# A change to a kernel

A Trainium2 kernel in Tile. Each change is traced through the code before it is run; then its result is given, and at the end why.

## The inputs

From the reference program:

~~~python
kernel_name = 'mk_cond_resid_d1_seqx_r4_d36b50'
def setup_inputs(seed: int=0):
    np.random.seed(seed)
    _w = jnp.asarray
    def _rec_inputs():
        import jax
        import jax.numpy as jnp
        _rk = jax.random.key(seed)
        x = -0.0005207 + 1.001 * jax.random.normal(jax.random.fold_in(_rk, 1), (8, 512, 256), jnp.float32)
        _lenS = 512 - jax.random.randint(jax.random.fold_in(_rk, 7), (8,), 0, max(1, 512 // 4) + 1, jnp.int32)
        _lenS2 = 512 - jax.random.randint(jax.random.fold_in(_rk, 8), (8,), 0, max(1, 512 // 4) + 1, jnp.int32)
        fside_Bx8_0 = jax.random.uniform(jax.random.fold_in(_rk, 11), (8, 8), jnp.float32, 0.0, 0.556406)
        condB_sharedgateprob = jax.random.uniform(jax.random.fold_in(_rk, 12), (8,), jnp.float32, 0.0, 0.794948)
        return (x, fside_Bx8_0, condB_sharedgateprob)
    x, fside_Bx8_0, condB_sharedgateprob = _rec_inputs()
    def _L0_cond_setup():
        import jax, jax.numpy as jnp
        import numpy as np
        E, B, S, D, F = (8, 2, 256, 256, 1024)
        key = jax.random.key(seed)
        ks = jax.random.split(key, 9)
        sc_d = 1.0 / np.sqrt(D)
        sc_f = 1.0 / np.sqrt(F)
        hidden_states = jax.random.normal(ks[0], (B, S, D), dtype=jnp.float32)
        gating_probs = jax.nn.softmax(jax.random.normal(ks[1], (B, E), dtype=jnp.float32), axis=-1)
        shared_gate_prob = jax.nn.sigmoid(jax.random.normal(ks[2], (B, 1), dtype=jnp.float32))
        Wg = jax.random.normal(ks[3], (E, D, F), dtype=jnp.float32) * sc_d
        Wu = jax.random.normal(ks[4], (E, D, F), dtype=jnp.float32) * sc_d
        Wd = jax.random.normal(ks[5], (E, F, D), dtype=jnp.float32) * sc_f
        Sg = jax.random.normal(ks[6], (D, F), dtype=jnp.float32) * sc_d
        Su = jax.random.normal(ks[7], (D, F), dtype=jnp.float32) * sc_d
        Sd = jax.random.normal(ks[8], (F, D), dtype=jnp.float32) * sc_f
        return {'hidden_states': hidden_states, 'gating_probs': gating_probs, 'shared_gate_prob': shared_gate_prob, 'Wg': Wg, 'Wu': Wu, 'Wd': Wd, 'Sg': Sg, 'Su': Su, 'Sd': Sd}
    _L0_cond_all = _L0_cond_setup()
    _L0_cond_in = {k: v for k, v in _L0_cond_all.items() if k in ('Wg', 'Wu', 'Wd', 'Sg', 'Su', 'Sd')}
    del _L0_cond_all
    return {'x': x, 'fside_Bx8_0': fside_Bx8_0, 'condB_sharedgateprob': condB_sharedgateprob, 'L0_cond_Wg': _L0_cond_in['Wg'], 'L0_cond_Wu': _L0_cond_in['Wu'], 'L0_cond_Wd': _L0_cond_in['Wd'], 'L0_cond_Sg': _L0_cond_in['Sg'], 'L0_cond_Su': _L0_cond_in['Su'], 'L0_cond_Sd': _L0_cond_in['Sd']}
~~~

## The kernel

This version passes the check below.

~~~python
from contextlib import ExitStack
import concourse.bass as bass
import concourse.tile as tile
from concourse import mybir
from concourse.bass import ts
from concourse.masks import make_identity
from concourse._compat import with_exitstack
F32 = mybir.dt.float32
AF = mybir.ActivationFunctionType
ALU = mybir.AluOpType
PSUM = bass.MemoryType.PSUM
@with_exitstack
def kernel_body(
    ctx: ExitStack,
    tc: tile.TileContext,
    x: bass.AP,
    gates: bass.AP,
    shared_gate: bass.AP,
    Wg: bass.AP,
    Wu: bass.AP,
    Wd: bass.AP,
    Sg: bass.AP,
    Su: bass.AP,
    Sd: bass.AP,
    out: bass.AP,
):
    nc = tc.nc
    B, S, D = x.shape
    E, _, F = Wg.shape
    P = 128
    KD = D // P
    NF = F // P
    NT = S // P
    NE = E + 1
    const = ctx.enter_context(tc.tile_pool(name="const", bufs=1))
    big = ctx.enter_context(tc.tile_pool(name="big", bufs=1))
    wpool = ctx.enter_context(tc.tile_pool(name="w", bufs=2))
    hpool = ctx.enter_context(tc.tile_pool(name="h", bufs=2))
    work = ctx.enter_context(tc.tile_pool(name="work", bufs=3))
    io = ctx.enter_context(tc.tile_pool(name="io", bufs=3))
    ps_gu = ctx.enter_context(tc.tile_pool(name="ps_gu", bufs=2, space=PSUM))
    ps_o = ctx.enter_context(tc.tile_pool(name="ps_o", bufs=2, space=PSUM))
    ps_t = ctx.enter_context(tc.tile_pool(name="ps_t", bufs=2, space=PSUM))
    ident = const.tile([P, P], F32, name="ident")
    make_identity(nc, ident)
    xT = [big.tile([P, KD, S], F32, tag=f"xT{b}", name=f"xT{b}") for b in range(B)]
    acc = [big.tile([P, KD, S], F32, tag=f"acc{b}", name=f"acc{b}") for b in range(B)]
    def load_x(b):
        xin = io.tile([P, NT, D], F32, tag="xin", name=f"xin{b}")
        nc.sync.dma_start(xin, x[b].rearrange("(p t) d -> p t d", t=NT))
        return xin
    def transpose_x(b, xin):
        for k in range(KD):
            pt = ps_t.tile([P, S], F32, tag="pt", name=f"ptx{b}_{k}")
            for t in range(NT):
                nc.tensor.transpose(pt[:, ts(t, P)], xin[:, t, ts(k, P)], ident)
            nc.vector.tensor_copy(xT[b][:, k, :], pt)
    def load_w(e):
        sg, su, sd = (Wg[e], Wu[e], Wd[e]) if e < E else (Sg, Su, Sd)
        wg = wpool.tile([P, KD, F], F32, tag="wg", name=f"wg{e}")
        wu = wpool.tile([P, KD, F], F32, tag="wu", name=f"wu{e}")
        wd = wpool.tile([P, NF, D], F32, tag="wd", name=f"wd{e}")
        n = 4 if e == 0 else 1
        for i in range(n):
            for t, s in ((wg, sg), (wu, su)):
                nc.sync.dma_start(
                    t[:, :, ts(i, F // n)],
                    s[:, ts(i, F // n)].rearrange("(k p) f -> p k f", p=P),
                )
        nc.sync.dma_start(wd, sd.rearrange("(f p) d -> p f d", p=P))
        return wg, wu, wd
    xins = {0: load_x(0)}
    weights = {0: load_w(0)}
    gt = const.tile([P, B, E], F32, name="gt")
    nc.scalar.dma_start(
        gt.rearrange("p b e -> p (b e)"),
        gates.rearrange("b e -> (b e)").partition_broadcast(P),
    )
    sgt = const.tile([P, B], F32, name="sgt")
    nc.scalar.dma_start(sgt, shared_gate.partition_broadcast(P))
    rest = const.tile([P, B], F32, name="rest")
    nc.vector.tensor_scalar(rest, sgt, -1.0, 1.0, ALU.mult, ALU.add)
    coef = const.tile([P, NE, B], F32, name="coef")
    for e in range(E):
        nc.vector.tensor_mul(coef[:, e, :], gt[:, :, e], rest)
    nc.vector.tensor_copy(coef[:, E, :], sgt)
    def gate_up(e, b):
        wg, wu, _ = weights[e]
        hT = hpool.tile([P, NF, S], F32, tag="hT", name=f"hT{e}_{b}")
        for f in range(NF):
            pg = ps_gu.tile([P, S], F32, tag="pg", name=f"pg{e}_{b}_{f}")
            pu = ps_gu.tile([P, S], F32, tag="pu", name=f"pu{e}_{b}_{f}")
            for ps, w in ((pg, wg), (pu, wu)):
                for k in range(KD):
                    nc.tensor.matmul(
                        ps,
                        w[:, k, ts(f, P)],
                        xT[b][:, k, :],
                        start=(k == 0),
                        stop=(k == KD - 1),
                    )
            g = work.tile([P, S], F32, tag="g", name=f"g{e}_{b}_{f}")
            nc.scalar.activation(g, pg, AF.Silu)
            nc.vector.tensor_mul(hT[:, f, :], g, pu)
        return hT
    def down(e, b, hT):
        wd = weights[e][2]
        for k in range(KD):
            po = ps_o.tile([P, S], F32, tag="po", name=f"po{e}_{b}_{k}")
            for f in range(NF):
                nc.tensor.matmul(
                    po,
                    wd[:, f, ts(k, P)],
                    hT[:, f, :],
                    start=(f == 0),
                    stop=(f == NF - 1),
                )
            before = xT[b] if e == 0 else acc[b]
            nc.vector.scalar_tensor_tensor(
                acc[b][:, k, :],
                po,
                coef[:, e, b : b + 1],
                before[:, k, :],
                ALU.mult,
                ALU.add,
            )
    def store(b):
        ob = io.tile([P, NT, D], F32, tag="ob", name=f"ob{b}")
        for k in range(KD):
            pt = ps_t.tile([P, S], F32, tag="pt", name=f"pto{b}_{k}")
            for t in range(NT):
                nc.tensor.transpose(pt[:, ts(t, P)], acc[b][:, k, ts(t, P)], ident)
            nc.vector.tensor_copy(
                ob[:, :, ts(k, P)], pt.rearrange("p (t q) -> p t q", t=NT)
            )
        nc.sync.dma_start(out[b].rearrange("(p t) d -> p t d", t=NT), ob)
    units = [(e, b) for e in range(NE) for b in range(B)]
    hs = {}
    for i in range(len(units) + 2):
        if i < len(units):
            e, b = units[i]
            if e == 0:
                transpose_x(b, xins.pop(b))
                if b + 1 < B:
                    xins[b + 1] = load_x(b + 1)
            hs[i] = gate_up(e, b)
        if 1 <= i <= len(units):
            down(*units[i - 1], hs.pop(i - 1))
        if i >= 2 and units[i - 2][0] == NE - 1:
            store(units[i - 2][1])
        if i < len(units) and b == 0 and e + 1 < NE:
            weights.pop(e - 1, None)
            weights[e + 1] = load_w(e + 1)
_INS = [
    "x",
    "fside_Bx8_0",
    "condB_sharedgateprob",
    "L0_cond_Wg",
    "L0_cond_Wu",
    "L0_cond_Wd",
    "L0_cond_Sg",
    "L0_cond_Su",
    "L0_cond_Sd",
]
_OUTS = [((8, 512, 256), "float32")]
def kernel(**inputs):
    import numpy as _np
    import concourse.bacc as _bacc
    import concourse.tile as _tile
    from concourse import mybir as _mybir
    from concourse.bass_utils import run_bass_kernel_spmd as _run
    nc = _bacc.Bacc("TRN2", target_bir_lowering=False, num_devices=1)
    arrays, args = {}, []
    for name in _INS:
        a = _np.ascontiguousarray(inputs[name])
        arrays[f"in_{name}_dram"] = a
        args.append(nc.dram_tensor(f"in_{name}_dram", a.shape, _mybir.dt.from_np(a.dtype), kind="ExternalInput").ap())
    for i, (shape, dtype) in enumerate(_OUTS):
        dt = _mybir.dt.from_np(_np.dtype(dtype))
        args.append(nc.dram_tensor(f"out_{i}_dram", shape, dt, kind="ExternalOutput").ap())
    with _tile.TileContext(nc) as tc:
        kernel_body(tc, *args)
    r = _run(nc, [arrays], core_ids=[0])
    got = tuple(r.results[0][f"out_{i}_dram"] for i in range(len(_OUTS)))
    return got[0]
~~~

## The check

Each version is built for the chip and then run in the instruction-level simulator with its race detector on. The run must end, and the outputs must be finite and agree with the reference within bounds. A version can fail by a data race, a semaphore race, a deadlock, NaN or inf, wrong values, a read of memory that it has not written, or a refusal by the build. The simulator fills memory that was never written with NaN and refuses most reads of bytes that still belong to an earlier tile. Tile gives a tile its slot at its first write; tiles of one tag take their slots in the order in which the code first writes them, while other ready work may be reordered; a deadlock over slots is found when the kernel is built.

## Change 1, to the kernel above

~~~diff
--- before.py
+++ after.py
@@ -28,49 +28,41 @@
     B, S, D = x.shape
     E, _, F = Wg.shape
     P = 128
-    KD = D // P
-    NF = F // P
     NT = S // P
     NE = E + 1
+    NI = 4
+    GRP = F // (NI * P)
+    NH = B // NI
+    CI = (0.0, 1.0, -1.0, 2.0)
+    PAIRS = ((1, 0), (3, 2), (0, 2), (3, 0), (1, 2), (3, 1))
+    ZBANK = 2
     const = ctx.enter_context(tc.tile_pool(name="const", bufs=1))
-    big = ctx.enter_context(tc.tile_pool(name="big", bufs=1))
-    wpool = ctx.enter_context(tc.tile_pool(name="w", bufs=2))
-    hpool = ctx.enter_context(tc.tile_pool(name="h", bufs=2))
-    work = ctx.enter_context(tc.tile_pool(name="work", bufs=3))
-    io = ctx.enter_context(tc.tile_pool(name="io", bufs=3))
-    ps_gu = ctx.enter_context(tc.tile_pool(name="ps_gu", bufs=2, space=PSUM))
+    wpool = ctx.enter_context(tc.tile_pool(name="w", bufs=5))
+    atpool = ctx.enter_context(tc.tile_pool(name="at", bufs=3))
+    upool = ctx.enter_context(tc.tile_pool(name="u", bufs=3))
+    xpool = ctx.enter_context(tc.tile_pool(name="xp", bufs=4))
+    vpool = ctx.enter_context(tc.tile_pool(name="v", bufs=3))
+    bpool = ctx.enter_context(tc.tile_pool(name="b", bufs=2))
+    ppool = ctx.enter_context(tc.tile_pool(name="p", bufs=16))
+    hapool = ctx.enter_context(tc.tile_pool(name="ha", bufs=10))
+    hbpool = ctx.enter_context(tc.tile_pool(name="hb", bufs=13))
+    tpool = ctx.enter_context(tc.tile_pool(name="t", bufs=6))
+    apool = ctx.enter_context(tc.tile_pool(name="ap", bufs=1))
+    zpool = ctx.enter_context(tc.tile_pool(name="z", bufs=6))
+    spool = ctx.enter_context(tc.tile_pool(name="s", bufs=4))
+    dpool = ctx.enter_context(tc.tile_pool(name="d", bufs=3))
+    iopool = ctx.enter_context(tc.tile_pool(name="io", bufs=2))
+    dram = ctx.enter_context(
+        tc.tile_pool(name="dram", bufs=1, space=bass.MemoryType.DRAM)
+    )
+    ps_g = ctx.enter_context(tc.tile_pool(name="ps_g", bufs=3, space=PSUM))
     ps_o = ctx.enter_context(tc.tile_pool(name="ps_o", bufs=2, space=PSUM))
-    ps_t = ctx.enter_context(tc.tile_pool(name="ps_t", bufs=2, space=PSUM))
     ident = const.tile([P, P], F32, name="ident")
     make_identity(nc, ident)
-    xT = [big.tile([P, KD, S], F32, tag=f"xT{b}", name=f"xT{b}") for b in range(B)]
-    acc = [big.tile([P, KD, S], F32, tag=f"acc{b}", name=f"acc{b}") for b in range(B)]
-    def load_x(b):
-        xin = io.tile([P, NT, D], F32, tag="xin", name=f"xin{b}")
-        nc.sync.dma_start(xin, x[b].rearrange("(p t) d -> p t d", t=NT))
-        return xin
-    def transpose_x(b, xin):
-        for k in range(KD):
-            pt = ps_t.tile([P, S], F32, tag="pt", name=f"ptx{b}_{k}")
-            for t in range(NT):
-                nc.tensor.transpose(pt[:, ts(t, P)], xin[:, t, ts(k, P)], ident)
-            nc.vector.tensor_copy(xT[b][:, k, :], pt)
-    def load_w(e):
-        sg, su, sd = (Wg[e], Wu[e], Wd[e]) if e < E else (Sg, Su, Sd)
-        wg = wpool.tile([P, KD, F], F32, tag="wg", name=f"wg{e}")
-        wu = wpool.tile([P, KD, F], F32, tag="wu", name=f"wu{e}")
-        wd = wpool.tile([P, NF, D], F32, tag="wd", name=f"wd{e}")
-        n = 4 if e == 0 else 1
-        for i in range(n):
-            for t, s in ((wg, sg), (wu, su)):
-                nc.sync.dma_start(
-                    t[:, :, ts(i, F // n)],
-                    s[:, ts(i, F // n)].rearrange("(k p) f -> p k f", p=P),
-                )
-        nc.sync.dma_start(wd, sd.rearrange("(f p) d -> p f d", p=P))
-        return wg, wu, wd
-    xins = {0: load_x(0)}
-    weights = {0: load_w(0)}
+    gp = nc.gpsimd
+    ve = nc.vector
+    def weights(e):
+        return (Wg[e], Wu[e], Wd[e]) if e < E else (Sg, Su, Sd)
     gt = const.tile([P, B, E], F32, name="gt")
     nc.scalar.dma_start(
         gt.rearrange("p b e -> p (b e)"),
@@ -79,78 +71,396 @@
     sgt = const.tile([P, B], F32, name="sgt")
     nc.scalar.dma_start(sgt, shared_gate.partition_broadcast(P))
     rest = const.tile([P, B], F32, name="rest")
-    nc.vector.tensor_scalar(rest, sgt, -1.0, 1.0, ALU.mult, ALU.add)
+    ve.tensor_scalar(rest, sgt, -1.0, 1.0, ALU.mult, ALU.add)
     coef = const.tile([P, NE, B], F32, name="coef")
     for e in range(E):
-        nc.vector.tensor_mul(coef[:, e, :], gt[:, :, e], rest)
-    nc.vector.tensor_copy(coef[:, E, :], sgt)
-    def gate_up(e, b):
-        wg, wu, _ = weights[e]
-        hT = hpool.tile([P, NF, S], F32, tag="hT", name=f"hT{e}_{b}")
-        for f in range(NF):
-            pg = ps_gu.tile([P, S], F32, tag="pg", name=f"pg{e}_{b}_{f}")
-            pu = ps_gu.tile([P, S], F32, tag="pu", name=f"pu{e}_{b}_{f}")
-            for ps, w in ((pg, wg), (pu, wu)):
-                for k in range(KD):
+        ve.tensor_mul(coef[:, e, :], gt[:, :, e], rest)
+    ve.tensor_copy(coef[:, E, :], sgt)
+    scratch = {}
+    xhub = {}
+    def load_rows(pool, tag, b, name):
+        rows = []
+        for c in range(2):
+            t = pool.tile([P, 2, D], F32, tag=tag, name=f"{name}{b}_{c}")
+            nc.sync.dma_start(
+                t, x[b].rearrange("(p t) d -> p t d", t=NT)[:, 2 * c : 2 * c + 2, :]
+            )
+            rows.append(t)
+        return rows
+    def turn_x(h, i, first):
+        rows = load_rows(tpool, "t", NI * h + i, "xin")
+        xt = xpool.tile([P, 2, S], F32, tag="x", name=f"x{h}_{i}")
+        for k in (1, 0):
+            pool, tag = (ps_g, f"g{k}") if first else (ps_o, "po")
+            pt = pool.tile([P, S], F32, tag=tag, name=f"ptx{h}_{i}_{k}")
+            for t in range(NT):
+                nc.tensor.transpose(
+                    pt[:, ts(t, P)], rows[t // 2][:, t % 2, ts(k, P)], ident
+                )
+            if k == 1:
+                nc.scalar.copy(xt[:, 1], pt)
+            elif CI[i] == 0.0:
+                ve.tensor_copy(xt[:, 0], pt)
+            else:
+                ve.scalar_tensor_tensor(
+                    xt[:, 0], xt[:, 1], -CI[i], pt, ALU.mult, ALU.add
+                )
+            yield
+        xhub[h, i] = xt
+    def x_pair(h, p, make):
+        i, j = PAIRS[p]
+        v = vpool.tile([P, S], F32, tag="v", name=f"v{h}_{p}")
+        b = bpool.tile([P, 2, S], F32, tag="b", name=f"b{h}_{p}")
+        if make:
+            d = CI[i] - CI[j]
+            xi, xj = xhub[h, i], xhub[h, j]
+            gp.tensor_tensor(v, xi[:, 0], xj[:, 0], ALU.subtract)
+            if d != 1.0:
+                nc.scalar.mul(v, v, 1.0 / d)
+            gp.tensor_tensor(b[:, 0], v, xj[:, 1], ALU.add)
+            gp.tensor_tensor(b[:, 1], v, xi[:, 1], ALU.add)
+            scratch[h, p] = dram.tile([P, 3, S], F32, tag=f"xs{h}_{p}", name=f"xs{h}_{p}")
+            nc.sync.dma_start(scratch[h, p][:, 0], v)
+            nc.sync.dma_start(scratch[h, p][:, 1:3], b)
+        else:
+            nc.sync.dma_start(v, scratch[h, p][:, 0])
+            nc.sync.dma_start(b, scratch[h, p][:, 1:3])
+        return v, b
+    class Unit:
+        pass
+    units = []
+    for h in range(NH):
+        for e in range(NE):
+            for g in range(GRP):
+                u = Unit()
+                u.n, u.h, u.e, u.g = len(units), h, e, g
+                u.name = f"{h}_{e}_{g}"
+                u.raw, u.at, u.U, u.W, u.xp = {}, {}, {}, {}, {}
+                u.Ps, u.Qs, u.z, u.bank, u.h_ = {}, {}, {}, {}, {}
+                u.wd, u.sd, u.sg = {}, {}, {}
+                units.append(u)
+    def load_w(u, i):
+        t = wpool.tile([P, 2, 2, P], F32, tag="w", name=f"w{u.name}_{i}")
+        for m in range(2):
+            nc.sync.dma_start(
+                t[:, m],
+                weights(u.e)[m][:, ts(NI * u.g + i, P)].rearrange(
+                    "(k p) f -> p k f", p=P
+                ),
+            )
+        u.raw[i] = t
+    def scaled_sum(out_, s, a, b, sub):
+        if s in (1.0, -1.0):
+            if s == 1.0:
+                gp.tensor_tensor(out_, a, b, ALU.subtract if sub else ALU.add)
+            else:
+                assert not sub
+                gp.tensor_tensor(out_, b, a, ALU.subtract)
+        else:
+            ve.scalar_tensor_tensor(
+                out_, a, s, b, ALU.mult, ALU.subtract if sub else ALU.add
+            )
+    def make_at(u, i):
+        raw = u.raw[i]
+        if CI[i] == 0.0:
+            u.at[i] = raw[:, :, 1]
+            return
+        t = atpool.tile([P, 2, P], F32, tag="at", name=f"at{u.name}_{i}")
+        scaled_sum(t, CI[i], raw[:, :, 0], raw[:, :, 1], False)
+        u.at[i] = t
+    def make_pair(u, p):
+        i, j = PAIRS[p]
+        d = CI[i] - CI[j]
+        U = upool.tile([P, 2, P], F32, tag="u", name=f"u{u.name}_{p}")
+        gp.tensor_tensor(U, u.at[i], u.at[j], ALU.subtract)
+        W = bpool.tile([P, 2, 2, P], F32, tag="wb", name=f"wb{u.name}_{p}")
+        scaled_sum(W[:, 0], -d, u.raw[i][:, :, 0], U, False)
+        scaled_sum(W[:, 1], d, u.raw[j][:, :, 0], U, True)
+        u.U[p], u.W[p] = U, W
+    def load_d(u):
+        for I in range(2):
+            t = dpool.tile([P, 2, D], F32, tag="wd", name=f"wd{u.name}_{I}")
+            r0 = (NI * u.g + 2 * I) * P
+            nc.sync.dma_start(
+                t,
+                weights(u.e)[2][r0 : r0 + 2 * P].rearrange("(c p) d -> p c d", p=P),
+            )
+            s = dpool.tile([P, 4, P], F32, tag="sd", name=f"sd{u.name}_{I}")
+            a11, a21 = t[:, 0, 0:P], t[:, 0, P : 2 * P]
+            a12, a22 = t[:, 1, 0:P], t[:, 1, P : 2 * P]
+            gp.tensor_tensor(s[:, 0], a21, a22, ALU.add)
+            gp.tensor_tensor(s[:, 1], s[:, 0], a11, ALU.subtract)
+            gp.tensor_tensor(s[:, 2], a11, a21, ALU.subtract)
+            gp.tensor_tensor(s[:, 3], a12, s[:, 1], ALU.subtract)
+            u.wd[I] = {
+                1: a11, 2: a12, 3: s[:, 3], 4: a22, 5: s[:, 0], 6: s[:, 1], 7: s[:, 2]
+            }
+    def new_bank(u, m, name):
+        return ps_g.tile([P, S], F32, tag=f"g{m}", name=f"{name}{m}_{u.name}")
+    def finish(u, m, i, j, bank):
+        if m == 0:
+            s = spool.tile([P, S], F32, tag="sg", name=f"sg{i}{j}_{u.name}")
+            nc.scalar.activation(s, bank, AF.Silu)
+            u.sg[i, j] = s
+        else:
+            b = NI * u.h + j
+            pool, tag = (hapool, "ha") if j < 2 else (hbpool, "hb")
+            t = pool.tile([P, S], F32, tag=tag, name=f"h{i}{j}_{u.name}")
+            ve.scalar_tensor_tensor(
+                t, u.sg[i, j], coef[:, u.e, b : b + 1], bank, ALU.mult, ALU.mult
+            )
+            u.h_[i, j] = t
+    def P_step(u, i, m):
+        bank = new_bank(u, m, f"c{i}{i}")
+        u.bank[i, i, m] = bank
+        nc.tensor.matmul(
+            bank, u.raw[i][:, m, 0], xhub[u.h, i][:, 0], start=True, stop=True
+        )
+        t = ppool.tile([P, S], F32, tag="p", name=f"P{i}{m}_{u.name}")
+        nc.scalar.copy(t, bank)
+        u.Ps[i, m] = t
+        for p in range(ZBANK):
+            a, b = PAIRS[p]
+            if max(a, b) == i:
+                new_z(u, p, m, i, bank)
+    def new_z(u, p, m, i, bank=None):
+        o = sum(PAIRS[p]) - i
+        z = zpool.tile([P, S], F32, tag="z", name=f"z{i}{o}{m}_{u.name}")
+        if bank is None:
+            gp.tensor_tensor(z, u.Ps[i, m], u.Qs[o, m], ALU.add)
+        else:
+            ve.tensor_add(z, bank, u.Qs[o, m])
+        u.z[i, o, m] = z
+    def make_z(u, p, m):
+        for i in PAIRS[p]:
+            o = sum(PAIRS[p]) - i
+            if (i, o, m) not in u.z:
+                new_z(u, p, m, i)
+    def Q_step(u, i, m):
+        bank = u.bank[i, i, m]
+        nc.tensor.matmul(
+            bank, u.at[i][:, m], xhub[u.h, i][:, 1],
+            start=False, stop=True, skip_group_check=True,
+        )
+        finish(u, m, i, i, bank)
+        t = ppool.tile([P, S], F32, tag="p", name=f"Q{i}{m}_{u.name}")
+        ve.tensor_sub(t, bank, u.Ps[i, m])
+        u.Qs[i, m] = t
+    def R1_step(u, p, m):
+        i, j = PAIRS[p]
+        bank = new_bank(u, m, f"c{j}{i}")
+        u.bank[j, i, m] = bank
+        nc.tensor.matmul(bank, u.U[p][:, m], u.xp[p][0], start=True, stop=True)
+        seed = new_bank(u, m, f"c{i}{j}")
+        u.bank[i, j, m] = seed
+        ve.tensor_sub(seed, u.z[i, j, m], bank)
+        ve.tensor_add(bank, bank, u.z[j, i, m])
+    def R_step(u, p, m, r):
+        i, j = PAIRS[p] if r == 0 else PAIRS[p][::-1]
+        bank = u.bank[i, j, m]
+        nc.tensor.matmul(
+            bank, u.W[p][:, r, m], u.xp[p][1][:, r],
+            start=False, stop=True, skip_group_check=True,
+        )
+        finish(u, m, i, j, bank)
+    def T_sums(u, J, x):
+        for I in range(2):
+            h = {(r, c): u.h_[2 * I + r, 2 * J + c] for r in range(2) for c in range(2)}
+            a, b = {
+                5: (h[0, 1], h[0, 0]), 6: (h[1, 1], u.T.get((J, I, 5))),
+                7: (h[1, 1], h[0, 1]), 4: (h[1, 0], u.T.get((J, I, 6))),
+            }[x]
+            t = tpool.tile([P, S], F32, tag="t", name=f"T{x}_{I}{J}_{u.name}")
+            gp.tensor_tensor(t, a, b, ALU.subtract)
+            u.T[J, I, x] = t
+    def down(u, acc, ends):
+        u.T = {}
+        for J in range(2):
+            T_sums(u, J, 5)
+            for x in (1, 5, 2, 3, 7, 6, 4):
+                ahead = {1: 7, 5: 6, 2: 4}.get(x)
+                if ahead:
+                    T_sums(u, J, ahead)
+                po = ps_o.tile([P, S], F32, tag="po", name=f"po{x}_{J}_{u.name}")
+                seeded = (J, x) in acc
+                if seeded:
+                    nc.scalar.copy(po, acc[J, x])
+                for I in range(2):
+                    b = {
+                        1: u.h_[2 * I, 2 * J], 2: u.h_[2 * I + 1, 2 * J],
+                        3: u.h_[2 * I + 1, 2 * J + 1],
+                    }.get(x)
+                    if b is None:
+                        b = u.T[J, I, x]
+                    first = not seeded and I == 0
                     nc.tensor.matmul(
-                        ps,
-                        w[:, k, ts(f, P)],
-                        xT[b][:, k, :],
-                        start=(k == 0),
-                        stop=(k == KD - 1),
+                        po, u.wd[I][x], b,
+                        start=first, stop=True, skip_group_check=not first,
                     )
-            g = work.tile([P, S], F32, tag="g", name=f"g{e}_{b}_{f}")
-            nc.scalar.activation(g, pg, AF.Silu)
-            nc.vector.tensor_mul(hT[:, f, :], g, pu)
-        return hT
-    def down(e, b, hT):
-        wd = weights[e][2]
-        for k in range(KD):
-            po = ps_o.tile([P, S], F32, tag="po", name=f"po{e}_{b}_{k}")
-            for f in range(NF):
-                nc.tensor.matmul(
-                    po,
-                    wd[:, f, ts(k, P)],
-                    hT[:, f, :],
-                    start=(f == 0),
-                    stop=(f == NF - 1),
+                    if I == 1:
+                        if not seeded:
+                            acc[J, x] = apool.tile(
+                                [P, S], F32, tag=f"acc{J}{x}", name=f"acc{J}{x}_{u.h}"
+                            )
+                        nc.scalar.copy(acc[J, x], po)
+                    yield
+                if ends is not None:
+                    ends(J, x)
+    def store(h, J, acc):
+        def add(i, k):
+            ve.tensor_add(acc[J, i], acc[J, i], acc[J, k])
+        rows = {}
+        def turn(r, c, i):
+            if c not in rows:
+                rows[c] = load_rows(iopool, "io", NI * h + 2 * J + c, "xr")
+            pt = ps_o.tile([P, S], F32, tag="po", name=f"pto{h}_{J}_{c}_{r}")
+            for t in range(NT):
+                nc.tensor.transpose(pt[:, ts(t, P)], acc[J, i][:, ts(t, P)], ident)
+            for k in range(2):
+                xr = rows[c][k]
+                ve.tensor_add(
+                    xr[:, :, ts(r, P)],
+                    pt.rearrange("p (t d) -> p t d", t=NT)[:, 2 * k : 2 * k + 2],
+                    xr[:, :, ts(r, P)],
                 )
-            before = xT[b] if e == 0 else acc[b]
-            nc.vector.scalar_tensor_tensor(
-                acc[b][:, k, :],
-                po,
-                coef[:, e, b : b + 1],
-                before[:, k, :],
-                ALU.mult,
-                ALU.add,
-            )
-    def store(b):
-        ob = io.tile([P, NT, D], F32, tag="ob", name=f"ob{b}")
-        for k in range(KD):
-            pt = ps_t.tile([P, S], F32, tag="pt", name=f"pto{b}_{k}")
-            for t in range(NT):
-                nc.tensor.transpose(pt[:, ts(t, P)], acc[b][:, k, ts(t, P)], ident)
-            nc.vector.tensor_copy(
-                ob[:, :, ts(k, P)], pt.rearrange("p (t q) -> p t q", t=NT)
-            )
-        nc.sync.dma_start(out[b].rearrange("(p t) d -> p t d", t=NT), ob)
-    units = [(e, b) for e in range(NE) for b in range(B)]
-    hs = {}
-    for i in range(len(units) + 2):
-        if i < len(units):
-            e, b = units[i]
-            if e == 0:
-                transpose_x(b, xins.pop(b))
-                if b + 1 < B:
-                    xins[b + 1] = load_x(b + 1)
-            hs[i] = gate_up(e, b)
-        if 1 <= i <= len(units):
-            down(*units[i - 1], hs.pop(i - 1))
-        if i >= 2 and units[i - 2][0] == NE - 1:
-            store(units[i - 2][1])
-        if i < len(units) and b == 0 and e + 1 < NE:
-            weights.pop(e - 1, None)
-            weights[e + 1] = load_w(e + 1)
+        def put(c):
+            for k in range(2):
+                nc.sync.dma_start(
+                    out[NI * h + 2 * J + c].rearrange("(p t) d -> p t d", t=NT)[
+                        :, 2 * k : 2 * k + 2, :
+                    ],
+                    rows[c][k],
+                )
+        add(2, 1)
+        add(6, 1)
+        add(7, 6)
+        add(4, 7)
+        add(7, 5)
+        add(6, 5)
+        add(3, 6)
+        turn(0, 0, 2)
+        yield
+        turn(1, 0, 4)
+        put(0)
+        yield
+        turn(1, 1, 7)
+        yield
+        turn(0, 1, 3)
+        put(1)
+        yield
+    def gate_up(u, nxt):
+        first = u.g == 0 and u.e == 0
+        def prep(p):
+            u.xp[p] = x_pair(u.h, p, first)
+            make_pair(u, p)
+        prep(0)
+        for kind, i in (
+            ("Q", 0), ("P", 1), ("P", 2), ("Q", 1), ("Q", 2), ("P", 3), ("R", 0), ("Q", 3),
+        ):
+            for m in range(2):
+                if kind == "Q":
+                    Q_step(u, i, m)
+                    if i == 1:
+                        make_z(u, 0, m)
+                    if i == 3:
+                        make_z(u, 1, m)
+                elif kind == "P":
+                    P_step(u, i, m)
+                    if i == 3 and m == 1:
+                        prep(1)
+                else:
+                    R1_step(u, 0, m)
+                yield
+        for p in range(len(PAIRS)):
+            last = p + 1 == len(PAIRS)
+            if p + 2 < len(PAIRS):
+                prep(p + 2)
+            if nxt is not None:
+                if p >= 2:
+                    load_w(nxt, p - 2)
+                    make_at(nxt, p - 2)
+            for m in range(2):
+                if not last:
+                    R1_step(u, p + 1, m)
+                elif nxt is not None:
+                    P_step(nxt, 0, m)
+                yield
+                if p + 2 < len(PAIRS):
+                    make_z(u, p + 2, m)
+                for r in range(2):
+                    R_step(u, p, m, r)
+                    yield
+    HUB = "GGD" * 8
+    BLOCKS = ("GDGGDGGGD", "GDGGDGGGD", "GDGGDGDGGD", "GDGGDGGGD", "GDGGDGGGD", "GDGGDGDGGD")
+    ORDER = HUB + "".join(BLOCKS)
+    with tc.manual_schedule(engines={mybir.EngineType.PE, mybir.EngineType.Pool}):
+        load_w(units[0], 0)
+        make_at(units[0], 0)
+        for i in range(NI):
+            for _ in turn_x(0, i, True):
+                pass
+            if i:
+                load_w(units[0], i)
+                make_at(units[0], i)
+        for m in range(2):
+            P_step(units[0], 0, m)
+        behind = iter(())
+        acc = {}
+        pending = []
+        for u in units:
+            nxt = units[u.n + 1] if u.n + 1 < len(units) else None
+            g = gate_up(u, nxt)
+            turning = iter(())
+            nG = 0
+            for what in ORDER:
+                if what == "G":
+                    if nG == 4:
+                        if u.n:
+                            for _ in behind:
+                                pass
+                        if u.n:
+                            pv = units[u.n - 1]
+                            load_d(pv)
+                            if pv.e == 0 and pv.g == 0:
+                                acc = {}
+                            ends = None
+                            if pv.e == NE - 1 and pv.g == GRP - 1:
+                                def ends(J, x, h=pv.h, acc=acc):
+                                    if x == 4:
+                                        pending.append(store(h, J, acc))
+                            behind = down(pv, acc, ends)
+                    if u.e == NE - 1 and u.g == GRP - 1 and u.h + 1 < NH:
+                        if nG == 20:
+                            def turn_all(h=u.h + 1):
+                                for i in range(NI):
+                                    yield from turn_x(h, i, False)
+                            turning = turn_all()
+                        if nG >= 20 and nG % 3 == 0:
+                            next(turning, None)
+                    next(g)
+                    nG += 1
+                else:
+                    next(behind, None)
+                    if pending and what == "D":
+                        if next(pending[0], "end") == "end":
+                            pending.pop(0)
+            for _ in g:
+                pass
+            for _ in turning:
+                pass
+        for _ in behind:
+            pass
+        pv = units[-1]
+        load_d(pv)
+        def ends(J, x):
+            if x == 4:
+                pending.append(store(pv.h, J, acc))
+        for _ in down(pv, acc, ends):
+            if pending:
+                next(pending[0], None)
+        for s in pending:
+            for _ in s:
+                pass
 _INS = [
     "x",
     "fside_Bx8_0",
~~~

### Trace

1. Hunks in order.
 - Constants: `KD`, `NF` go; NI=4, GRP=1024/512=2, NH=8/4=2, `CI`, `PAIRS`, `ZBANK` come.
 - Pools: new SBUF pools, a DRAM pool, `ps_g` (3 slots each for g0, g1) and `ps_o` (2).
 - Helpers: `load_rows` and `turn_x` (tag "t", bufs=6), `x_pair`, `load_w`, `make_at`, `make_pair`, `load_d`.
 - Gate/up: `P_step`, `Q_step`, `R1_step`, `R_step`, `z` tiles, h tiles in tags ha and hb.
 - Down: `T_sums` (also tag "t" of `tpool`), seeded `po` banks, `acc` tiles, `store`.
 - Driver: `ORDER` string, inside `tc.manual_schedule` for PE and Pool.

2. PSUM: 3+3+2 = 8 banks of 2 KiB. It fits exactly.

3. SBUF bytes per partition: const 512+256+32+32+288 = 1120; w 10240; at 3072; u 3072; xp 16384; v 6144; b 8192 and wb 4096; p 32768; ha 20480; hb 26624; t 12288; acc 14×2048 = 28672; z 12288; s 8192; wd and sd 12288; io 4096. The sum is 210016, against about 208 KiB. It fits by about 2,800 bytes.

4. Are the gate/up formulas right? The hub tile holds x' = x0 − c·x1 and `at` = c·w0 + w1, so P+Q = w0·x0 + w1·x1. For a pair, `seed` = P_i + Q_j − U·v; adding (U − d·w_i)(v + x_j1) with d·v = x'_i − x'_j leaves w_i0·x_j0 + w_i1·x_j1. The mirror bank reduces the same way with d·w_j − U. The algebra closes.

5. Operand legality: `ve.tensor_sub(seed, u.z[i, j, m], bank)` has one PSUM input and an fp32 PSUM output. `finish` reads `sg` from SBUF and one bank. The `gp` calls touch SBUF only. Legal.

6. W slots (wb, 2): `prep(p + 2)` writes W[p+2] once `R_step(p)` has released W[p], so its writer (Pool, or VectorE for pairs 3 and 4) waits there while PE goes on. Does a down matmul on PE, placed before `R_step(p,1,1)`, need a T that Pool makes after that prep? T7, T6 and T4 are made 8 D steps before use, more than a block. T5 for J=1 is made at D16 (third D of block 2) and used at D18 (block 3), after block 2's last R_step. No cycle here. The b tag has the same form.

7. Slots for h: ha holds 8 of the old unit and gains h00 and h11 in the hub, making 10; by block 0, T7 and x=1 have released column-1 and column-0 tiles. hb reaches 13 at pair 2; pair 3 needs one more, and D16 (T5 and T7 of J=1) releases h03 and h23. Closed.

8. g banks: at `R1_step(u, 0, m)`, c33, c10 and c01 are the three live ones, c22 having ended at Q2. Later seeds wait for `R_step(p)`, which needs nothing from them, and other vector work may go ahead. Closed.

9. Tag "t". `down` takes two slots for each x of T5, T7, T6 and T4. With `HUB = "GGD" * 8`, the new `behind` is made at nG==4, after D0 and D1. The steps are then:
 - D2: T5 and T7 made, x=1 first matmul. D3: x=1 second.
 - D4: T6 made, x=5 first; live T5, T7, T6 = 6 tiles. D5: x=5 second, T5 ends.
 - D6: T4 made in T5's slots; live T7, T6, T4 = 6 tiles. D7: x=2 second.
 - D8, D9: x=3, which reads only an h tile.
 - D10, D11: x=7, the first matmuls to read T7. D12, D13 read T6; D14, D15 read T4.
 From D6 until D10 all six slots are taken. Ordinary units have no other user of the tag, so they run.

10. Who else takes tag "t"? `rows = load_rows(tpool, "t", NI * h + i, "xin")` in `turn_x`. Before the first unit nothing else is live there. The second use is in unit 17 (h=0, e=8, g=1), where `if nG >= 20 and nG % 3 == 0: next(turning, None)` first fires at nG==21, before `next(g)` number 21.

11. Where does nG==21 fall among the D steps? The hub uses G0–G15 and D0–D7. Block 0 is `"GDGGDGGGD"`: G16 D8 G17 G18 D9 G19 G20 G21 D10. The turn therefore stands after D9 and before G21 and D10, with `behind` = down(units[16]). Its T7, T6 and T4, two tiles each, hold all six slots.

12. The first `next(turning)` writes two row tiles by DMA and issues `nc.tensor.transpose(pt[:, ts(t, P)], rows[t // 2][:, t % 2, ts(k, P)], ident)`. The DMA must wait for a "t" slot. The earliest release is T7 of I=0, whose only reader is the x=7 matmul at D10. `tc.manual_schedule(engines={PE, Pool})`, by its name and arguments, keeps PE in written order, so that matmul stands behind the transpose. Cycle: transpose → row DMA → slot of T7 → D10's matmul → transpose.

13. Could another order escape? T6 and T4 are first read by matmuls later still (D12, D14), and Pool's reads of T5 and T6 in making T6 and T4 are already past. The sync DMA is free to run early, but earlier "t" tiles are first written before it in code order, so it cannot take a slot ahead of T4. Moving it would not help T4 either, which needs those slots. The cycle does not depend on timing.

14. Another place: `nc.scalar.copy(po, acc[J, x])` followed by `start=False` needs written-bits set in that bank. The Trainium skill's page on PSUM says a first_mm write clears the whole bank's bits and a flagless matmul overwrites where a bit is clear. Four transposes in one `ps_o` bank, if each carries that flag, leave only the last 128 columns set, and a later seeded `po` would lose its seed. The flag inside `nc.tensor.transpose` is not printed, so this stays possible only, and it would show only in a run.

15. Weighing: arithmetic, bank counts and space close. The "t" slots do not: six live T tiles meet two row tiles whose reader on PE precedes every releasing matmul. That is met while building, ahead of any possible wrong value. The forecast is a deadlock over slots, the one reservation being that the internals of `manual_schedule` are not printed.

Verdict before the run: it deadlocks (chance of passing: 13 in 100).

### Result

The version deadlocked.

~~~text
DeadlockException: Deadlock detected!
Tile xr1_0_8513 (needed by I-8514, InstDMACopy from kernel.py::85) is waiting for a slot of tag 'io' of pool 'io' (bufs=2); all of that tag's slots are held by xr0_0_8451, xr0_1_8453.
Tile w1_0_0_1_7979 (needed by I-7980, InstDMACopy from kernel.py::145) is waiting for a slot of tag 'w' of pool 'w' (bufs=5); all of that tag's slots are held by w0_8_1_0_7434, w0_8_1_1_7494, w0_8_1_2_7545, w0_8_1_3_7579, w1_0_0_0_7902.
Tile b0_2_7773 (needed by I-7775, InstDMACopy from kernel.py::127) is waiting for a slot of tag 'b' of pool 'b' (bufs=2); all of that tag's slots are held by b0_0_7615, b0_1_7729.
Tile wd0_8_1_1_8169 (needed by I-8170, InstDMACopy from kernel.py::184) is waiting for a slot of tag 'wd' of pool 'd' (bufs=3); all of that tag's slots are held by wd0_8_0_0_7650, wd0_8_0_1_7657, wd0_8_1_0_8162.
Tile xin4_0_7813 (needed by I-7814, InstDMACopy from kernel.py::85) is waiting for a slot of tag 't' of pool 't' (bufs=6); all of that tag's slots are held by T4_00_0_8_0_7749, T4_10_0_8_0_7751, T6_00_0_8_0_7709, T6_10_0_8_0_7711, T7_00_0_8_0_7676, T7_10_0_8_0_7678.
Tile wb0_8_1_2_7778 (needed by I-7779, InstTensorTensor from kernel.py::158) is waiting for a slot of tag 'wb' of pool 'b' (bufs=2); all of that tag's slots are held by wb0_8_1_0_7620, wb0_8_1_1_7734.
Tile v0_5_7970 (needed by I-7972, InstDMACopy from kernel.py::126) is waiting for a slot of tag 'v' of pool 'v' (bufs=3); all of that tag's slots are held by v0_2_7772, v0_3_7830, v0_4_7893.
If the tiles on a line above must be live at the same time, raise bufs= for their tag or give some of them another tag.
  line 491, in kernel: with _tile.TileContext(nc) as tc:
~~~

## Trying a fix

Steps 9 to 13 found this fault. In the message, `xin4_0_7813` waits for tag 't' (bufs=6), held by `T4_00`, `T4_10`, `T6_00`, `T6_10`, `T7_00` and `T7_10` of unit 0_8_0. The turned rows need slots outside that tag; `io`'s two equal-sized slots are idle then.

~~~diff
--- before.py
+++ after.py
@@ -89,5 +89,5 @@
         return rows
     def turn_x(h, i, first):
-        rows = load_rows(tpool, "t", NI * h + i, "xin")
+        rows = load_rows(iopool, "io", NI * h + i, "xin")
         xt = xpool.tile([P, 2, S], F32, tag="x", name=f"x{h}_{i}")
         for k in (1, 0):
~~~

The row tiles of one batch fill both `io` slots and leave with its k=0 transposes, which wait for no T tile. Tag "t" then peaks at its six T tiles. Space stays at 210016 bytes, and the turn's eight steps end in unit 17, before `store` needs `io` in unit 18. The risk left is step 14: a seeded `po` after four transposes in a `ps_o` bank could lose its seed. Passing is the likelier end. Chance of passing: 72 in 100.

The patched version gave wrong values.

~~~text
output 0 (8, 512, 256): relative error 3.141e-01 (under 2e-2 is asked for); farthest at (3, 10, 182): 3.9522204399108887 for 0.3247619867324829
~~~

### A second try, on top of the first

The run shows that the slot deadlock is gone and that a fault it hid now shows: the lost seed of step 14. `down` copies `acc[J, x]` into `po` and adds with `start=False`. The turn in unit 17 and `store` put four transposes into the same `ps_o` banks. Each likely clears the bank's written-bits, so only columns 384 to 511 stay set, and the next seeded matmul overwrites the rest. Element (3, 10, 182) fits: row 10 is t=2, p=2, hence column 258, and batch 3 is J=1, whose `down` runs on after `store` of J=0. The Winograd sums and the adds in `store` recount correctly. One repair is to stop relying on old bits in the `ps_o` banks. Only `down` seeds `ps_o` banks, so starting each group afresh and adding the old sum at evacuation serves both transposing places.

~~~diff
--- before.py
+++ after.py
@@ -284,6 +284,4 @@
                 po = ps_o.tile([P, S], F32, tag="po", name=f"po{x}_{J}_{u.name}")
                 seeded = (J, x) in acc
-                if seeded:
-                    nc.scalar.copy(po, acc[J, x])
                 for I in range(2):
                     b = {
@@ -293,5 +291,5 @@
                     if b is None:
                         b = u.T[J, I, x]
-                    first = not seeded and I == 0
+                    first = I == 0
                     nc.tensor.matmul(
                         po, u.wd[I][x], b,
@@ -299,9 +297,11 @@
                     )
                     if I == 1:
-                        if not seeded:
+                        if seeded:
+                            ve.tensor_add(acc[J, x], acc[J, x], po)
+                        else:
                             acc[J, x] = apool.tile(
                                 [P, S], F32, tag=f"acc{J}{x}", name=f"acc{J}{x}_{u.h}"
                             )
-                        nc.scalar.copy(acc[J, x], po)
+                            nc.scalar.copy(acc[J, x], po)
                     yield
                 if ends is not None:
~~~

Every `po` group now opens with a full-width `start=True` matmul, so bits left by transposes cannot matter there. The add takes one PSUM input and waits only for the second matmul and the old sum, so no new cycle forms, and no tile is added. What remains is the seeded `ps_g` bank of unit 0: a slot used so far only by `turn_x` would lose part of its seed. Three earlier full-width groups probably cover all slots. Chance of passing: 84 in 100.

The patched version passed the check.

The pass bears out that the seeds in `ps_o` banks were what the second fault touched; on a chip the patched version was not run. It cures both faults and keeps the Winograd scheme and the written PE order. Given up are the seeds in `ps_o` banks and, for every turn, the row slots of tag `t`. The seeds that `R1_step` writes with `ve.tensor_sub(seed, u.z[i, j, m], bank)` stay, and still rest on bits that earlier matmuls left set in their `ps_g` banks; per `ps_g` tag five full-width groups come before the first seed: c00, c11, c22, c33, c01.

## Why change 1 failed

Two rules decide the case. A slot is freed only after its tile's last access, so where `tc.manual_schedule` fixes PE's order, a reader placed behind the waiting instruction cannot free it. That PE keeps the written order is read from the call's name and arguments. Before the change the rows had tag `xin` of their own, and PE's order was left free.

The second rule is the Trainium skill's, on its page on PSUM: a copy by ScalarE does not set the written-bits, and a matmul without the first flag adds only where the bit is set. Before the change no bank was seeded: each group in `down` opened with `start=(f == 0)`, and the transposes had `ps_t` to themselves.

On a chip. The build stops while the instructions are being ordered, so no program exists and nothing reaches a chip.

The trace in hindsight. Steps 9 to 12 decided the deadlock. Steps 12 and 13 rested on the unprinted working of `manual_schedule`, read from its name and arguments; the result supports that reading. Step 3's sum recounts to 210016 bytes, and no space refusal was reported.

Step 14 named the second fault and said that only a run would show it. The first try's run gave wrong values, and the patched version, which adds the old sum with `ve.tensor_add(acc[J, x], acc[J, x], po)`, passed. This supports step 14's reading of the transpose flag, which is still not printed. With that doubt already written down, the first try could have carried the second mend too.

To carry over. When a load shares a pool tag with tiles of another stream and an engine's order is set by hand, count the live tiles at the exact interleave point, and check that the instruction which frees a slot does not stand behind one on that engine that needs the load. When a bank is seeded by a copy, check also what last wrote that bank: transposes in between can leave its written-bits clear.
